# A change to a kernel

A Trainium2 kernel in raw Bass. Each change is traced through the code before it is run; then its result is given, and at the end why.

## The inputs

From the reference program:

~~~python
kernel_name = 'mk_adaln_attn_ffn_d1_seqx_r8_93ae92'
~~~

The reference program's inputs, by name, type and shape:

~~~text
x: float32 [128, 32, 128]
itok_B_0_2: int32 [128]
itok_B_0_63: int32 [128]
L0_cond_W1: float32 [128, 32]
L0_cond_b1: float32 [32]
L0_cond_v: float32 [32]
L0_attn_W_kv_down: float32 [128, 128]
L0_attn_W_k_up: float32 [128, 128]
L0_attn_W_v_up: float32 [128, 128]
L0_attn_W_q: float32 [128, 128]
L0_attn_W_q_rope: float32 [128, 32]
L0_attn_W_k_rope: float32 [128, 32]
L0_attn_W_o: float32 [128, 128]
L0_cond2_W: float32 [64, 128, 128]
L0_cond2_b: float32 [64, 128]
L0_ffn_gate_w: float32 [64, 128]
L0_ffn_gate_bias: float32 [64]
L0_ffn_We_gate: float32 [64, 128, 64]
L0_ffn_We_up: float32 [64, 128, 64]
L0_ffn_We_down: float32 [64, 64, 128]
L0_ffn_Ws_gate: float32 [128, 64]
L0_ffn_Ws_up: float32 [128, 64]
L0_ffn_Ws_down: float32 [64, 128]
~~~

## The kernel

This version passes the check below. Parts that the changes do not touch are left out, as marked.

~~~python
import numpy as np
import concourse.bass as bass
from concourse import mybir
from concourse.alu_op_type import AluOpType as ALU
from contextlib import ExitStack
F32 = mybir.dt.float32
F32R = mybir.dt.float32r
I32 = mybir.dt.int32
ACT = mybir.ActivationFunctionType
AX = mybir.AxisListType.X
P = 128
D = 128
SEQ = 32
NSEQ = 128
HEADS, HD = 16, 8
ROPE = 32
TOK = 512
NBLK = NSEQ * SEQ // TOK
TILES = TOK // P
SPT = P // SEQ
SPB = TOK // SEQ
CATS = 64
E, F = 64, 64
GROUPS, PER_GROUP, TOP_GROUPS, TOP_K = 8, 8, 4, 8
ROUTE_SCALE = 2.5
NPAIR = E // 2
UNITS = NPAIR + 1
ATT_SCALE = 1.0 / float(np.sqrt(HD + ROPE))
MASKED = -1.0e30
HG = 4
NG = HEADS // HG
VC = HD + 1
W_COLS, W_TOTAL = {}, 0
# ... lines 34 to 37 left out
C_COLS, C_TOTAL = {}, 0
# ... lines 39 to 41 left out
def shape_constants():
    c = np.zeros((P, C_TOTAL), np.float32)
    def col(name):
        a, w = C_COLS[name]
        return c[:, a:a + w]
    p = np.arange(P)
    j = (p % SEQ)[:, None]
    l = np.arange(SEQ)[None, :]
    col("ident")[:] = np.eye(P)
    col("head_of_group")[:] = (p % 32 // HD)[:, None] == np.arange(HG)
    col("group")[:] = (p // 32)[:, None] == np.arange(NG)
    col("causal")[:] = np.where(l <= j, 0.0, MASKED)
    col("side")[:] = np.sign(l - j)
# ... lines 55 to 66 left out
def adaln_attention_moe(nc, x_tok, x_feat, prompt, cats, cond_w, cond_b, weights, consts, gate_bias,
                        we_gate, we_up, we_down, ws_gu, ws_down, out):
    ctx = ExitStack()
    with ctx:
        def sb(name, shape, dt=F32):
            return ctx.enter_context(nc.sbuf_tensor(name, shape, dt))
        def sem(name):
            return ctx.enter_context(nc.semaphore(name))
        w = sb("w", [P, W_TOTAL])
        c = sb("c", [P, C_TOTAL])
        W = {n: w[:, a:a + k] for n, (a, k) in W_COLS.items()}
        C = {n: c[:, a:a + k] for n, (a, k) in C_COLS.items()}
        with ExitStack() as early:
            def sb_early(name, shape):
                return early.enter_context(nc.sbuf_tensor(name, shape, F32))
            wg_raw, wu_raw = sb_early("wg_raw", [P, UNITS, P]), sb_early("wu_raw", [P, NPAIR, P])
            wd_raw = sb_early("wd_raw", [P, UNITS, D])
            x_early = sb_early("x_early", [P, 6, TOK])
            spread_p = sb_early("spread_p", [P, 2, TOK])
        wg_lo, wu_lo = sb("wg_lo", [P, UNITS, P], F32R), sb("wu_lo", [P, NPAIR, P], F32R)
        wd_lo = sb("wd_lo", [P, UNITS, D], F32R)
        hid_hi, hid_lo = sb("hid_hi", [P, 3, TOK], F32R), sb("hid_lo", [P, 3, TOK], F32R)
        c_hi1, c_lo1 = sb("c_hi1", [P, TOK], F32R), sb("c_lo1", [P, TOK], F32R)
        wg_hi, wu_hi = sb("wg_hi", [P, UNITS, P], F32R), sb("wu_hi", [P, NPAIR, P], F32R)
        wd_hi = sb("wd_hi", [P, UNITS, D], F32R)
        k_w, v_w = sb("k_w", [P, D]), sb("v_w", [P, D])
        rope_w = sb("rope_w", [P, P])
        vrep = sb("vrep", [P, TILES, SEQ])
        gbias = sb("gbias", [P, E])
        cat_row = sb("cat_row", [CATS, NSEQ], I32)
        cat_bias = sb("cat_bias", [P, NSEQ])
        xf = sb("xf", [P, TOK])
        s_t = sb("s_t", [P, TILES, HEADS * SEQ])
        small = sb("small", [P, 16])
        h_feat = sb("h_feat", [P, TOK])
        q_grp = sb("q_grp", [P, NG, TOK])
        k_blk = sb("k_blk", [P, HG, TOK])
        wcat = k_blk[:, :, :].rearrange("p a b -> p (a b)").rearrange("p (s h) -> p s h", h=D)
        v_blk = sb("v_blk", [P, TILES, SPT, NG, HG * VC])
        pt_sb = sb("pt_sb", [P, 2, NG * P])
        rot = pt_sb[0:2 * ROPE]
        rope_sum = sb("rope_sum", [2 * ROPE, TOK])
        k_rope = sb("k_rope", [ROPE, TOK])
        rope_mask = sb("rope_mask", [P, TILES, SEQ])
        head_max = sb("head_max", [P, TILES, HEADS])
        rden = sb("rden", [P, TILES, HEADS])
        att = sb("att", [P, TILES, HEADS, HD])
        att_feat = h_feat
        x2_next = sb("x2_next", [P, TOK])
        c2_tok = att[:, :, :, :].rearrange("p t h d -> p (t h d)")
        c2 = sb("c2", [P, TOK])
        score = sb("score", [P, TILES, E])
        biased = sb("biased", [P, TILES, E])
        rt = sb("rt", [P, 3, TILES * E])
        best = sb("best", [P, TILES, 8])
        cw = sb("cw", [P, TILES, E])
        cw_feat = sb("cw_feat", [2 * E, TOK // 2])
        c_hi = [sb("c_hi0", [P, TOK], F32R), c_hi1]
        c_lo = [sb("c_lo0", [P, TOK], F32R), c_lo1]
        NCW = 4
        NH = 3
        cwb = sb("cwb", [P, NCW, TOK])
        act_w = sb("act_w", [P, NH, TOK])
        hid = sb("hid", [P, NH, TOK])
        y = sb("y", [P, TOK])
        xf_in = [x_early[:, i, :] for i in range(4)] + [cwb[:, i, :] for i in range(4)]
        xt_in = [x_early[:, 4, :], x_early[:, 5, :], act_w[:, 2, :], hid[:, 2, :], y[:, :]] \
            + [x_early[:, i, :] for i in range(3)]
        pooled = [h_feat[:, :]] + [k_blk[:, i, :] for i in range(4)] + [act_w[:, 2, :], y[:, :], hid[:, 2, :]]
        wcat_first = cwb[:, :, :].rearrange("p a b -> p (a b)").rearrange("p (s h) -> p s h", h=D)
        pool_pt = [spread_p[:, i, :].rearrange("p (t s j) -> p t s j", t=TILES, s=SPT) for i in range(2)]
        tiles32 = "p a (n l) -> p (a n) l"
        sel = act_w[:, 0:2, :].rearrange(tiles32, l=SEQ)
        pool_p = hid[:, 0:2, :].rearrange(tiles32, l=SEQ)
        stats = cw_feat[:, 0:8 * NSEQ // SPT].rearrange("p (k n) -> p k n", k=8)
        pt_i = best[:, :, :].rearrange("p a n -> p (a n)")[:, 0:NSEQ // SPT].bitcast(I32)
        cat_table = c2[0:CATS, 0:D]
        onehot = c2[0:CATS, D:D + NSEQ]
        h_dram = nc.dram_tensor("pooled_scratch", [P, NBLK * TOK], F32).ap()
        cw_dram = nc.dram_tensor("cw_scratch", [E, NSEQ * SEQ], F32).ap()
        def bank(name):
            return ctx.enter_context(nc.psum_tensor(name, [P, 512], F32))
        A0, A1, A2 = bank("A0"), bank("A1"), bank("A2")
        G = [bank("G0"), bank("G1")]
        U = [bank("U0"), bank("U1")]
        Y = bank("Y")
        S = {}
        for name in """consts_in prompt_in cats_in x_in0 x_in1 x_in2 xt_in0 xt_in1 xt_in2 xt_in3 blank pt_blank
# ... lines 155 to 157 left out
                h_in res_in krope_in krope_ready wcat_in cw_stored y_free cwb_in0 cwb_in1 cwb_in2 cwb_in3
                q_ps rope_ps k_ps q_ready rot_ready rope_summed k_ready v_ps v_ready rope_score_ps rope_mask_ready
                score_tile_ps biased_tile sub_tile prob_tile probT_ps probT_ready av_ps att_ready attT_ps attT_ready
                wo_ps x2_ready c2tok_ps c2tok_ready c2_ps c2_ready gate_ps tanh_gate score_ready biased_ready cw_ready cwT_ps cwT_ready
                dve_chain c_hi_ready c_lo_ready x2_moved gate_done silu_done up_done weighted hid_ready hi_ready
# ... lines 163 to 166 left out
        AHEAD = 5
        STEPS = 33
        EXPS = 10
        LENT = EXPS - AHEAD + 1
        OVER = 4
        Y_STORED = 3
        X2_MOVED = 9
        def steps_in(p, b, last=False):
            if last or b is None:
                return [(p + AHEAD, b)] if b is not None and p + AHEAD < STEPS else []
            return [(p + AHEAD, b)] if p + AHEAD < STEPS else [(p + AHEAD - STEPS, b + 1)]
        def pipeline(unit):
            for b in range(NBLK):
                following = b + 1 if b + 1 < NBLK else None
                for p in range(UNITS):
                    unit(b, p, b % 2, following, b == NBLK - 2, b > 0)
        def opening(blk):
            return isinstance(blk, int) and blk == 0
        def gate_bank(p):
            return A0 if p == LENT else U[0] if p == NPAIR else G[p % 2]
        def up_bank(p):
            return A2 if p == LENT else U[p % 2]
        def wait(eng, name, value):
            if not (isinstance(value, int) and value <= 0):
                eng.wait_ge(S[name], value)
        POOLED = [(0, 1), (1, 4), (4, 8)]
        NSPLIT = 24
        BEFORE_UNITS = 17
        SPLIT_UNITS = range(11, 11 + NSPLIT + 1 - BEFORE_UNITS)
        CHAIN = 25
        CWT = 31
        ROUND, LOW = 22, 30
        ROUTE_FULL = {22: [0], 23: [2], 24: [4], 25: [6, 7], 26: [9], 27: [11], 28: [13], 29: [15]}
        ROUTE_HALF = {23: 1, 24: 3, 25: 5, 26: 8, 27: 10, 28: 12, 29: 14}
        WARM_BLANK = 14
        WARM = {9: 4, 12: 2, 13: 2, 14: 2, 15: 2, 21: 24}
        def half_tile(i):
            k, m = divmod(i, 3)
            part = slice(4 * k, 4 * k + 4)
            return tuple(a[:, part, :].rearrange("p a b -> p (a b)")
                         for a in ((wg_hi, wg_lo, wg_raw), (wu_hi, wu_lo, wu_raw), (wd_hi, wd_lo, wd_raw))[m])
        block = ctx.enter_context(nc.Block())
        @block.sync
        def _(sp):
            sp.dma_start(c[:, :], consts).then_inc(S["consts_in"], 16)
            sp.dma_start(w[:, :], weights).then_inc(S["consts_in"], 16)
            sp.dma_start(xf_in[0], x_feat[:, bass.ts(0, TOK)]).then_inc(S["x_in0"], 16)
            sp.dma_start(pt_i, prompt).then_inc(S["prompt_in"], 16)
            sp.dma_start(xt_in[0].rearrange("p (t d) -> p t d", d=D), x_tok[:, 0:TILES, :]).then_inc(S["xt_in0"], 16)
            for i in range(1, NBLK):
                if i == 4:
                    sp.dma_start(cat_row[:, :], cats.to_broadcast([CATS, NSEQ])).then_inc(S["cats_in"], 16)
                    sp.dma_start(cat_table, cond_b).then_inc(S["cats_in"], 16)
                    sp.dma_start(gbias[:, :], gate_bias.to_broadcast([P, E])).then_inc(S["cats_in"], 16)
                sp.dma_start(xf_in[i], x_feat[:, bass.ts(i, TOK)]).then_inc(S["x_in1" if i < 4 else "x_in2"], 16)
            def weight_load(i):
                k, m = divmod(i, 3)
                src = (we_gate, we_up, we_down)[m][:, bass.ts(k, TOK)]
                sp.dma_start(half_tile(i)[2], src).then_inc(w_in[i], 16)
            def token_load(i, name):
                sp.dma_start(xt_in[i].rearrange("p (t d) -> p t d", d=D), x_tok[:, bass.ts(i, TILES), :])\
                    .then_inc(S[name], 16)
            kinds = []
            def attention_loads(p, blk):
# ... lines 231 to 242 left out
                elif 13 <= p < 17:
                    if p == 13 and opening(blk):
                        sp.wait_ge(S["hidden_ps"], 3)
                    elif p == 13:
                        sp.wait_ge(S["score_tile_ps"], blk * TILES + TILES)
                    for s in range(4 * (p - 13), 4 * (p - 13) + 4):
                        sp.dma_start((wcat_first if opening(blk) else wcat)[:, s, :], cond_w[bass.ds(kinds[s] * D, D), :]).then_inc(S["wcat_in"], 16)
                elif p == 21 and not (isinstance(blk, int) and blk == NBLK - 1):
                    sp.wait_ge(S["wo_ps"], blk + 1)
# ... lines 252 to 280 left out
            def unit_loads(b, p, par, following, last, prev):
                for step, blk in steps_in(p, following, last):
                    attention_loads(step, blk)
                if p < NPAIR:
                    sp.wait_ge(S["weighted"], b * NPAIR + (NPAIR + p - NCW + 1))
                    if p == 0:
                        sp.sem_inc(S["load_turn"], 1)
                        sp.wait_ge(S["c2tok_ps"], b + 1)
                        sp.wait_ge(S["cw_stored"], (b + 1) * 32)
                    sp.sem_inc(S["load_turn"], 1)
                    src = cw_dram[2 * p:2 * p + 2, bass.ds(b * TOK, TOK)].unsqueeze(0).to_broadcast([F, 2, TOK])
                    sp.dma_start(cwb[:, p % NCW, :], src).then_inc(cwb_in[p % NCW], 16)
            pipeline(unit_loads)
            sp.wait_ge(S["h_in"], 16 * (NBLK - 1))
            sp.wait_ge(S["y_free"], 16 * NBLK + 16)
        @block.scalar
        def _(act):
            def turned_probs(t, blk):
                act.wait_ge(S["probT_ps"], blk * TILES + t + 1)
                if t >= 2:
                    act.wait_ge(S["av_ps"], blk * TILES + t - 1)
                nc.scalar.copy(pt_sb[:, t % 2, :], (G[1] if opening(blk) else A1)[:, :]).then_inc(S["probT_ready"], 1)
            def attention_step(p, blk):
                if 1 <= p < 5:
                    if p == 1:
                        act.wait_ge(S["q_ps"], blk + 1)
                    nc.scalar.mul(q_grp[:, p - 1, :], A2[:, :], C["group"][:, p - 1:p]).then_inc(S["q_ready"], 1)
                elif 5 <= p < 9:
                    s = p - 5
                    if s == 0:
                        act.wait_ge(S["v_ps"], blk + 1)
                    for r in range(HG):
                        src = A0[32 * s:32 * s + 32, :].rearrange("p (t c r d) -> p t c r d", t=TILES, c=NG, r=HG)
                        dst = v_blk[32 * r:32 * r + 32, :, s, :, r * VC:r * VC + HD]
                        last = nc.scalar.copy(dst, src[:, :, :, r, :])
                    last.then_inc(S["v_ready"], 1)
                elif p == EXPS and opening(blk):
                    for t in range(TILES):
                        act.wait_ge(S["sub_tile"], t + 1)
                        nc.scalar.activation(s_t[:, t, :], s_t[:, t, :], ACT.Exp, scale=ATT_SCALE)\
                            .then_inc(S["prob_tile"], 1)
                        if t >= 1:
                            turned_probs(t - 1, 0)
                    turned_probs(TILES - 1, 0)
                elif p == EXPS:
                    for t in range(TILES):
                        act.wait_ge(S["sub_tile"], blk * TILES + t + 1)
                        nc.scalar.activation(s_t[:, t, :], s_t[:, t, :], ACT.Exp, scale=ATT_SCALE)\
                            .then_inc(S["prob_tile"], 1)
                        if t == 2 and not opening(blk):
                            rounded(blk - 1, p - AHEAD)
                elif 12 <= p < 16 and not opening(blk):
                    turned_probs(p - 12, blk)
                elif p == 17:
                    act.wait_ge(S["attT_ps"], blk + 1)
                    nc.scalar.copy(att_feat[:, :], A1[:, :]).then_inc(S["attT_ready"], 1)
                elif p == 19:
                    act.wait_ge(S["c2tok_ps"], blk + 1)
                    nc.scalar.copy(c2_tok, A1[:, :]).then_inc(S["c2tok_ready"], 1)
                elif p == 21:
                    act.wait_ge(S["gate_ps"], blk + 1)
                    nc.scalar.activation(score[:, :, :].rearrange("p t e -> p (t e)"), A2[:, 0:TILES * E], ACT.Tanh,
                                         scale=0.5).then_inc(S["tanh_gate"], 1)
                    act.wait_ge(S["tanh_gate"], blk + 1)
                    nc.scalar.activation(score[:, :, :].rearrange("p t e -> p (t e)"),
                                         score[:, :, :].rearrange("p t e -> p (t e)"), ACT.Copy, bias=0.5,
                                         scale=0.5).then_inc(S["score_ready"], 1)
                elif p == CWT:
                    act.wait_ge(S["cwT_ps"], blk + 1)
                    wait(act, "cw_stored", blk * 32)
                    nc.scalar.copy(cw_feat[:, :], A0[:, 0:TOK // 2]).then_inc(S["cwT_ready"], 1)
                elif p == CWT + 1:
                    dst = cw_dram[:, bass.ds(blk * TOK, TOK)].rearrange("e (u two n) -> e u two n", two=2, n=P)
# ... lines 354 to 357 left out
            def round_input(blk, par):
                if not opening(blk):
                    act.wait_ge(S["gate_done"], (blk - 1) * UNITS + 1)
                act.wait_ge(S["c2_ready"], blk + 1)
                nc.scalar.copy(c_hi[par][:, :], c2[:, :]).then_inc(S["c_hi_ready"], 1)
            def split(i):
                if i < NSPLIT:
                    act.wait_ge(w_in[i], 16)
                    hi, lo, raw = half_tile(i)
                    nc.scalar.copy(hi, raw).then_inc(S["split_hi"], 1)
                else:
                    act.wait_ge(S["ws_in"], 32)
                    nc.scalar.copy(wg_hi[:, NPAIR, :], wg_raw[:, NPAIR, :])
                    nc.scalar.copy(wd_hi[0:F, NPAIR, :], wd_raw[0:F, NPAIR, :]).then_inc(S["split_hi"], 1)
            act.sem_inc(S["y_free"], 16)
            act.wait_ge(S["blank"], 1)
            nc.scalar.activation(small[:, :], small[:, :], ACT.Tanh).then_inc(S["blank"], 1)
            def pool_hidden(g):
                act.wait_ge(S["hidden_ps"], g + 1)
                n = P * (POOLED[g][1] - POOLED[g][0])
                nc.scalar.activation(s_t[:, g, 0:n], (A0, G[0], U[1])[g][:, 0:n], ACT.Tanh, bias=W["b1"])\
                    .then_inc(S["tanh_done"], 1)
            def pool_exp(g):
                act.wait_ge(S["pool_sub"], g + 1)
                part = pool_p[:, TILES * POOLED[g][0]:TILES * POOLED[g][1], :]
                nc.scalar.activation(part, part, ACT.Exp).then_inc(S["pool_exp"], 1)
            def pooled_out(i):
                act.wait_ge(S["pooled_ps"], i + 1)
                if i == 1:
                    act.wait_ge(S["score_tile_ps"], TILES)
                nc.scalar.copy(pooled[i], Y[:, :]).then_inc(S["pooled_ready"], 1)
                act.wait_ge(S["pooled_ready"], i + 1)
                act.dma_start(h_dram[:, bass.ts(i, TOK)], pooled[i]).then_inc(S[f"h_stored{i}"], 16)
            act.wait_ge(S["consts_in"], 32)
            pool_hidden(0)
# ... lines 393 to 402 left out
            act.wait_ge(S["pooled_ps"], 1)
            nc.scalar.copy(h_feat[:, :], A0[:, :]).then_inc(S["pooled_ready"], 1)
            split(0)
            split(1)
            for p in range(UNITS):
# ... lines 408 to 414 left out
                elif p == EXPS:
                    pool_exp(2)
                    act.wait_ge(S["cat_ps"], 1)
                    nc.scalar.copy(cat_bias[:, :], Y[:, 0:NSEQ]).then_inc(S["cat_read"], 1)
                    split(4)
                    split(5)
# ... lines 421 to 436 left out
            def silu(b, p):
                act.wait_ge(S["gate_done"], b * UNITS + p + 1)
                if p < NPAIR:
                    nc.scalar.activation(gate_bank(p)[:, :], gate_bank(p)[:, :], ACT.Silu).then_inc(S["silu_done"], 1)
                else:
                    act.wait_ge(S["hid_ready"], b * UNITS + p - NH + 1)
                    nc.scalar.activation(act_w[0:F, p % NH, :], gate_bank(p)[0:F, :], ACT.Silu)\
                        .then_inc(S["silu_done"], 1)
            def rounded(b, p):
                act.wait_ge(S["hid_ready"], b * UNITS + p + 1)
                n = P if p < NPAIR else F
                nc.scalar.copy(hid_hi[0:n, p % NH, :], hid[0:n, p % NH, :]).then_inc(S["hi_ready"], 1)
            def unit(b, p, par, following, last, prev):
                steps = steps_in(p, following, last)
                lent = following is not None and p in (LENT, LENT + 1)
                silu(b, p)
                if not lent:
                    if p > 0:
                        rounded(b, p - 1)
                    elif prev:
                        rounded(b - 1, UNITS - 1)
                for step, blk in steps:
                    attention_step(step, blk)
                    if step == ROUND:
                        round_input(blk, 1 - par)
                if lent and p == LENT + 1:
                    rounded(b, p - 1)
                if p == Y_STORED and prev:
                    act.wait_ge(S["y_ready"], b + 1)
                    act.dma_start(out[:, bass.ds(b * TOK - TOK, TOK)], y[:, :]).then_inc(S["y_free"], 16)
                if not prev and p in SPLIT_UNITS:
                    split(BEFORE_UNITS + p - SPLIT_UNITS[0])
                if p == 0 and not prev:
                    pooled_out(7)
                if p == X2_MOVED and not prev:
                    act.wait_ge(S["h_stored6"], 16)
                if p == X2_MOVED:
                    act.wait_ge(S["y_free"], b * 16 + 16)
                    nc.scalar.copy(y[:, :], x2_next[:, :]).then_inc(S["x2_moved"], 1)
            for p in range(AHEAD):
                attention_step(p, 1)
            pooled_out(5)
            pooled_out(6)
            pipeline(unit)
            rounded(NBLK - 1, UNITS - 1)
            act.wait_ge(S["y_ready"], NBLK + 1)
            act.dma_start(out[:, bass.ts(NBLK - 1, TOK)], y[:, :]).then_inc(S["y_free"], 16)
        @block.gpsimd
        def _(pool):
            def rope_add(blk):
                pool.wait_ge(S["rot_ready"], blk + 1)
                nc.gpsimd.tensor_add(rope_sum[:, :], rot[:, 0, :], rot[:, 1, :]).then_inc(S["rope_summed"], 1)
            def attention_step(p, blk):
                if 6 <= p < 10:
                    t = p - 6
                    pool.wait_ge(S["biased_tile"], blk * TILES + t + 1)
                    s = s_t[:, t, :].rearrange("p (h k) -> p h k", k=SEQ)
                    nc.gpsimd.tensor_sub(s, s, head_max[:, t, :].unsqueeze(2).to_broadcast([P, HEADS, SEQ]))\
                        .then_inc(S["sub_tile"], 1)
                elif p == 20:
                    pool.wait_ge(S["score_ready"], blk + 1)
                    nc.gpsimd.tensor_add(biased[:, :, :], score[:, :, :],
                                         gbias[:, :].unsqueeze(1).to_broadcast([P, TILES, E])).then_inc(S["biased_ready"], 1)
            def split(i):
                pool.wait_ge(S["split_hi"], i + 1)
                if i < NSPLIT:
                    hi, lo, raw = half_tile(i)
                    nc.gpsimd.tensor_sub(lo, raw, hi.bitcast(F32)).then_inc(S["split_lo"], 1)
                else:
                    nc.gpsimd.tensor_sub(wg_lo[:, NPAIR, :], wg_raw[:, NPAIR, :], wg_hi[:, NPAIR, :].bitcast(F32))
                    nc.gpsimd.tensor_sub(wd_lo[0:F, NPAIR, :], wd_raw[0:F, NPAIR, :],
                                         wd_hi[0:F, NPAIR, :].bitcast(F32)).then_inc(S["split_lo"], 1)
            for i in range(2):
                last = nc.gpsimd.memset(pool_pt[i], 0.0)
            last.then_inc(S["pt_blank"], 1)
            nc.gpsimd.memset(v_blk[:, :, :, :, :], 0.0).then_inc(S["setup"], 1)
            pool.wait_ge(S["setup"], 1)
            v_ones = v_blk[:, :, :, :, :].rearrange("p t s c m -> p (t s c) m")
            for r in range(HG):
                last = nc.gpsimd.memset(v_ones[32 * r:32 * r + 32, :, r * VC + HD:r * VC + VC], 1.0)
            last.then_inc(S["setup"], 1)
            rope_add(0)
# ... lines 519 to 532 left out
            def unit(b, p, par, following, last, prev):
                pool.wait_ge(S["hi_ready"], b * UNITS + p + 1)
                n = P if p < NPAIR else F
                nc.gpsimd.tensor_sub(hid_lo[0:n, p % NH, :], hid[0:n, p % NH, :],
                                     hid_hi[0:n, p % NH, :].bitcast(F32)).then_inc(S["lo_ready"], 1)
                if not prev and p in SPLIT_UNITS:
                    split(BEFORE_UNITS + p - SPLIT_UNITS[0])
                for step, blk in steps_in(p, following, last):
                    if step == 1:
                        rope_add(blk)
                    attention_step(step, blk)
            pipeline(unit)
        @block.vector
        def _(dve):
            steps = [0]
            def chain(ins, blk):
                steps[0] += 1
                ins.then_inc(S["dve_chain"], 1)
                dve.wait_ge(S["dve_chain"], blk * CHAIN + steps[0])
            def rotate(blk):
                dve.wait_ge(S["rope_ps"], blk + 1)
                for i in range(2):
                    rows = slice(2 * ROPE * i, 2 * ROPE * (i + 1))
                    last = nc.vector.tensor_mul(
                        rot[:, i, :].rearrange("p (s t) -> p s t", t=SEQ),
                        A0[rows, :].rearrange("p (s t) -> p s t", t=SEQ),
                        C["rotary"][rows].unsqueeze(1).to_broadcast([2 * ROPE, SPB, SEQ]))
                last.then_inc(S["rot_ready"], 1)
            def after_chain(blk):
                dve.wait_ge(S["dve_chain"], blk * CHAIN + steps[0])
            def attention_step(p, blk):
                if p == 0:
                    steps[0] = 0
                elif 1 <= p < 5:
                    if p == 2 and opening(blk):
                        dve.wait_ge(S["rope_summed"], 1)
                        nc.vector.tensor_copy(k_rope[:, :], rope_sum[ROPE:2 * ROPE, :]).then_inc(S["krope_ready"], 1)
                    h = p - 1
                    if h == 0:
                        dve.wait_ge(S["k_ps"], blk + 1)
                    nc.vector.tensor_scalar(k_blk[:, h, :], A1[:, :], C["head_of_group"][:, h:h + 1], None, ALU.mult)\
                        .then_inc(S["k_ready"], 1)
                elif p == 5:
                    dve.wait_ge(S["rope_score_ps"], blk + 1)
                    nc.vector.tensor_add(rope_mask[:, :, :], A2[:, 0:TILES * SEQ].rearrange("p (t k) -> p t k", k=SEQ),
                                         C["causal"].unsqueeze(1).to_broadcast([P, TILES, SEQ]))\
                        .then_inc(S["rope_mask_ready"], 1)
                elif 6 <= p < 10:
                    t = p - 6
                    if t == 0:
                        dve.wait_ge(S["rope_mask_ready"], blk + 1)
                    dve.wait_ge(S["score_tile_ps"], blk * TILES + t + 1)
                    s = s_t[:, t, :].rearrange("p (h k) -> p h k", k=SEQ)
                    chain(nc.vector.tensor_add(s, (A2, A1)[t % 2][:, :].rearrange("p (h k) -> p h k", k=SEQ),
                                               rope_mask[:, t, :].unsqueeze(1).to_broadcast([P, HEADS, SEQ])), blk)
                    nc.vector.tensor_reduce(head_max[:, t, :], s, AX, ALU.max).then_inc(S["biased_tile"], 1)
                elif 13 <= p < 17:
                    t = p - 13
                    ps = (A0, A2)[t % 2][:, 0:HEADS * VC].rearrange("p (h m) -> p h m", m=VC)
                    dve.wait_ge(S["av_ps"], blk * TILES + t + 1)
                    chain(nc.vector.reciprocal(rden[:, t, :], ps[:, :, HD]), blk)
                    nc.vector.tensor_mul(att[:, t, :, :], ps[:, :, 0:HD],
                                         rden[:, t, :].unsqueeze(2).to_broadcast([P, HEADS, HD]))\
                        .then_inc(S["att_ready"], 1)
                elif p == 18:
                    wait(dve, "x2_moved", blk)
                    dve.wait_ge(S["res_in"], 16 * blk + 16)
                    dve.wait_ge(S["wo_ps"], blk + 1)
                    nc.vector.tensor_add(x2_next[:, :], A0[:, :], xf[:, :]).then_inc(S["x2_ready"], 1)
                elif p == 20:
                    dve.wait_ge(S["c2_ps"], blk + 1)
                    nc.vector.tensor_add(c2[:, :].rearrange("p (s t) -> p s t", t=SEQ),
                                         A0[:, :].rearrange("p (s t) -> p s t", t=SEQ),
                                         cat_bias[:, bass.ds(blk * SPB, SPB)].unsqueeze(2).to_broadcast([P, SPB, SEQ]))\
                        .then_inc(S["c2_ready"], 1)
                elif p in ROUTE_FULL:
                    for step in ROUTE_FULL[p]:
                        routing(step, blk)
            def attention_half_step(p, blk):
                if p in ROUTE_HALF:
                    routing(ROUTE_HALF[p], blk)
            flat = biased[:, :, :].rearrange("p t (g e) -> p (t g) e", e=PER_GROUP)
            TG = TILES * GROUPS
            rest = rt[:, 0, :].rearrange("p (t e) -> p t e", e=E)
            TAKEN, NO_SCORE = -3.0e38, 3.0e38
            def sorted_pair(level, which):
                width, at = PER_GROUP >> (level + 1), TG * (PER_GROUP - (PER_GROUP >> level))
                return rt[:, which, at:at + TG * width].rearrange("p (n w) -> p n w", w=width)
            def merge(level):
                width = PER_GROUP >> (level + 1)
                v, low = sorted_pair(level - 1, 0), sorted_pair(level - 1, 1)
                nc.vector.tensor_tensor(sorted_pair(level, 0), v[:, :, 0:width], v[:, :, width:2 * width], ALU.max)
                nc.vector.tensor_tensor(sorted_pair(level, 1), v[:, :, 0:width], v[:, :, width:2 * width], ALU.min)
                return nc.vector.tensor_tensor(others(level), low[:, :, 0:width], low[:, :, width:2 * width], ALU.max)
            def others(level):
                width = PER_GROUP >> (level + 1)
                return rt[:, 2, 0:TG * width].rearrange("p (n w) -> p n w", w=width)
            def routing(step, blk):
                if step not in (0, 6, 8, 11, 12):
                    after_chain(blk)
                group_score, group_left = rt[:, 2, 64:64 + TG], rt[:, 2, 128:128 + TG]
                if step == 0:
                    dve.wait_ge(S["biased_ready"], blk + 1)
                    a, b = flat[:, :, 0:PER_GROUP // 2], flat[:, :, PER_GROUP // 2:PER_GROUP]
                    nc.vector.tensor_tensor(sorted_pair(0, 0), a, b, ALU.max)
                    last = nc.vector.tensor_tensor(sorted_pair(0, 1), a, b, ALU.min)
                elif step in (1, 3):
# ... lines 640 to 670 left out
                elif step == 15:
# ... lines 672 to 674 left out
                    nc.vector.tensor_mul(cw[:, :, :], rest, small[:, 4:4 + TILES].unsqueeze(2)
                                         .to_broadcast([P, TILES, E])).then_inc(S["cw_ready"], 1)
                    assert steps[0] == CHAIN, steps[0]
                    return
# ... lines 679 to 683 left out
            def setup(ins):
                pool_steps[0] += 1
                ins.then_inc(S["pool_chain"], 1)
                dve.wait_ge(S["pool_chain"], pool_steps[0])
# ... lines 688 to 690 left out
            def tiles_of(a, g):
                return a[:, TILES * POOLED[g][0]:TILES * POOLED[g][1]]
            def over_row(a, g):
                return tiles_of(a, g).unsqueeze(2).to_broadcast([P, TILES * (POOLED[g][1] - POOLED[g][0]), SEQ])
            def select(first, last):
                n = TILES * (last - first)
                return nc.vector.tensor_tensor(
                    sel[:, TILES * first:TILES * last, :], C["side"].unsqueeze(1).to_broadcast([P, n, SEQ]),
                    target[:, TILES * first:TILES * last].unsqueeze(2).to_broadcast([P, n, SEQ]), ALU.is_equal)
            def pool_scores(g):
                n = SEQ * TILES * (POOLED[g][1] - POOLED[g][0])
                part = tiles_of(pool_p, g)
                dve.wait_ge(S["score_ps"], g + 1)
                setup(nc.vector.scalar_tensor_tensor(
                    part, tiles_of(sel, g), MASKED, (A1, U[0], G[0])[g][:, 0:n].rearrange("p (n l) -> p n l", l=SEQ),
                    ALU.mult, ALU.add))
                setup(nc.vector.tensor_reduce(tiles_of(largest, g), part, AX, ALU.max))
                nc.vector.tensor_sub(part, part, over_row(largest, g)).then_inc(S["pool_sub"], 1)
            def pool_weights(g):
                part = tiles_of(pool_p, g)
                dve.wait_ge(S["pool_exp"], g + 1)
                setup(nc.vector.tensor_reduce(tiles_of(total, g), part, AX, ALU.add))
                setup(nc.vector.tensor_mul(tiles_of(total, g), tiles_of(total, g), tiles_of(count[1], g)))
                setup(nc.vector.reciprocal(tiles_of(largest, g), tiles_of(total, g)))
                nc.vector.tensor_mul(part, part, over_row(largest, g)).then_inc(S["pool_prob"], 1)
                dve.wait_ge(S["pool_prob"], g + 1)
            def spread(i):
                if i >= 2:
                    dve.wait_ge(S["pooled_ps"], i - 1)
                for s in range(SPT):
                    rows = slice(SEQ * s, SEQ * s + SEQ)
                    last = nc.vector.transpose(pool_pt[i % 2][rows, :, s, :], pool_p[rows, bass.ts(i, TILES), :])
                last.then_inc(S["pool_spread"], 1)
# ... lines 724 to 763 left out
            def rest_of_input(blk, par):
                dve.wait_ge(S["c_hi_ready"], blk + 1)
                nc.vector.tensor_sub(c_lo[par][:, :], c2[:, :], c_hi[par][:, :].bitcast(F32)).then_inc(S["c_lo_ready"], 1)
# ... lines 767 to 775 left out
            def total(blk):
                dve.wait_ge(S["down_done"], blk * UNITS + UNITS)
                dve.wait_ge(S["x2_moved"], blk + 1)
                nc.vector.tensor_add(y[:, :], Y[:, :], y[:, :]).then_inc(S["y_ready"], 1)
            def unit(b, p, par, following, last, prev):
# ... lines 781 to 793 left out
                if p < NPAIR:
                    dve.wait_ge(S["up_done"], b * NPAIR + p + 1)
                    dve.wait_ge(S["weighted"], (b + 1) * NPAIR + p + 1)
                else:
                    dve.wait_ge(S["down_done"], b * UNITS + p - NH + 1)
                n, up = (P, up_bank(p)[:, :]) if p < NPAIR else (F, gate_bank(p)[F:2 * F, :])
                nc.vector.tensor_mul(hid[0:n, p % NH, :], act_w[0:n, p % NH, :], up).then_inc(S["hid_ready"], 1)
                for step, blk in now:
# ... lines 802 to 807 left out
            total(NBLK - 1)
        @block.tensor
        def _(pe):
            def mm(dst, lhsT, rhs, **k):
                k.setdefault("start", True)
                k.setdefault("stop", True)
                return nc.tensor.matmul(dst, lhsT, rhs, **k)
            def first_products(blk):
                if opening(blk):
                    pe.wait_ge(S["folded"], 1)
                    pe.wait_ge(S["pool_sub"], 1)
                    pe.wait_ge(S["pooled_ready"], 1)
                else:
                    pe.wait_ge(S["h_in"], blk * 16)
                wait(pe, "cwT_ready", blk)
                mm(A0[:, :], rope_w[:, :], h_feat[:, :]).then_inc(S["rope_ps"], 1)
                mm(A2[:, :], W["q"], h_feat[:, :]).then_inc(S["q_ps"], 1)
                mm(A1[:, :], k_w[:, :], h_feat[:, :]).then_inc(S["k_ps"], 1)
            def value_products(blk):
                pe.wait_ge(S["rot_ready"], blk + 1)
                for t in range(TILES):
                    last = mm(A0[:, bass.ts(t, P)], h_feat[:, bass.ts(t, P)], v_w[:, :])
                last.then_inc(S["v_ps"], 1)
            def attention_step(p, blk):
                if p == STEPS - 1:
                    if not (isinstance(blk, int) and blk in (0, NBLK - 1)):
                        first_products(blk + 1)
                elif p == 2 and opening(blk):
                    value_products(blk)
                elif p == 5:
                    if not opening(blk):
                        value_products(blk)
                    pe.wait_ge(S["q_ready"], blk * NG + NG)
                    if opening(blk):
                        pe.wait_ge(S["krope_ready"], 1)
                    else:
                        pe.wait_ge(S["krope_in"], blk * 16)
                    for s in range(SPB):
                        t, r = divmod(s, SPT)
                        last = mm(A2[32 * r:32 * r + 32, bass.ts(t, SEQ)], rope_sum[0:ROPE, bass.ts(s, SEQ)],
                                  k_rope[:, bass.ts(s, SEQ)])
                    last.then_inc(S["rope_score_ps"], 1)
                elif p in (6, 8):
                    for t in (p - 6, p - 5):
                        if t == 0:
                            pe.wait_ge(S["rope_mask_ready"], blk + 1)
                            pe.wait_ge(S["k_ready"], blk * HG + HG)
                        elif t >= 2:
                            pe.wait_ge(S["biased_tile"], blk * TILES + t - 1)
                        for g in range(NG):
                            for r in range(SPT):
                                tok = bass.ts(t * SPT + r, SEQ)
                                last = mm((A2, A1)[t % 2][32 * r:32 * r + 32, bass.ts(g, P)], q_grp[:, g, tok], k_blk[:, :, tok])
                        last.then_inc(S["score_tile_ps"], 1)
                if 12 <= p < 16:
                    t = p - 12
                    pe.wait_ge(S["prob_tile"], blk * TILES + t + 1)
                    if t > 0:
                        pe.wait_ge(S["probT_ready"], blk * TILES + t)
                    elif not opening(blk):
                        pe.wait_ge(S["biased_tile"], blk * TILES + TILES)
                    for g in range(NG):
                        last = nc.tensor.transpose((G[1] if opening(blk) else A1)[:, bass.ts(g, P)], s_t[:, t, bass.ts(g, P)], C["ident"])
                    last.then_inc(S["probT_ps"], 1)
                if 13 <= p < 17:
                    t = p - 13
                    pe.wait_ge(S["probT_ready"], blk * TILES + t + 1)
                    if t == 0:
                        if opening(blk):
                            pe.wait_ge(S["v_ready"], TILES)
                        else:
                            pe.wait_ge(S["weighted"], blk * NPAIR + LENT + 1)
                    elif t == 1 and opening(blk):
                        pe.wait_ge(S["biased_tile"], TILES - 1)
                    elif t == 1:
                        pe.wait_ge(S["hid_ready"], (blk - 1) * UNITS + LENT + 1)
                    elif t >= 2:
                        pe.wait_ge(S["att_ready"], blk * TILES + t - 1)
                    for g in range(NG):
                        for r in range(SPT):
                            last = mm((A0, A2)[t % 2][32 * r:32 * r + 32, bass.ts(g, HG * VC)],
                                      pt_sb[:, t % 2, g * P + 32 * r:g * P + 32 * r + 32], v_blk[:, t, r, g, :])
                    last.then_inc(S["av_ps"], 1)
                elif p == 17:
                    pe.wait_ge(S["att_ready"], blk * TILES + TILES)
                    for t in range(TILES):
                        last = nc.tensor.transpose(A1[:, bass.ts(t, P)], att[:, t, :, :].rearrange("p h d -> p (h d)"),
                                                   C["ident"])
                    last.then_inc(S["attT_ps"], 1)
                elif p == 18:
                    pe.wait_ge(S["attT_ready"], blk + 1)
                    mm(A0[:, :], W["o"], att_feat[:, :]).then_inc(S["wo_ps"], 1)
                elif p == 19:
                    pe.wait_ge(S["x2_ready"], blk + 1)
                    pe.wait_ge(S["wcat_in"], blk * (16 * SPB) + 16 * SPB)
                    for s in range(SPB):
                        t, r = divmod(s, SPT)
                        last = mm(A1[32 * r:32 * r + 32, bass.ts(t, D)], x2_next[:, bass.ts(s, SEQ)],
                                  (wcat_first if opening(blk) else wcat)[:, s, :])
                    last.then_inc(S["c2tok_ps"], 1)
                elif p == 20:
                    pe.wait_ge(S["c2tok_ready"], blk + 1)
                    for t in range(TILES):
                        last = nc.tensor.transpose(A0[:, bass.ts(t, P)], c2_tok[:, bass.ts(t, D)], C["ident"])
                    last.then_inc(S["c2_ps"], 1)
                elif p == 21:
                    pe.wait_ge(S["c2_ready"], blk + 1)
                    for t in range(TILES):
                        last = mm(A2[:, bass.ts(t, E)], c2[:, bass.ts(t, P)], W["gate"])
                    last.then_inc(S["gate_ps"], 1)
                elif p == CWT:
# ... lines 919 to 927 left out
            first, width = W_COLS["k"][0], 2 * D + 2 * ROPE
            mm(A2[:, 0:width], W["kvT"], w[:, first:first + width]).then_inc(S["fold_ps"], 1)
            def warm(n):
                for _ in range(n):
                    mm(U[1][:, 0:P], C["ident"], C["ident"])
            def pool_hidden(g):
                first, last = POOLED[g]
                pe.wait_ge(S[f"x_in{g}"], 16 * (last - first))
                for i in range(first, last):
                    for t in range(TILES):
                        ins = mm((A0, G[0], U[1])[g][32 * t:32 * t + 32, bass.ts(i - first, P)], W["w1"],
                                 xf_in[i][:, bass.ts(t, P)])
                ins.then_inc(S["hidden_ps"], 1)
            def pool_scores(g):
                n = POOLED[g][1] - POOLED[g][0]
                pe.wait_ge(S["tanh_done"], g + 1)
                dst = (A1, U[0], G[0])[g][:, 0:P * n].rearrange("p (i t l) -> p i t l", t=TILES, l=SEQ)
                hidden = s_t[:, g, 0:P * n].rearrange("p (i n) -> p i n", n=P)
                for t in range(TILES):
                    for s in range(SPT):
                        last = mm(dst[32 * s:32 * s + 32, :, t, :], vrep[:, t, :], hidden[:, :, bass.ts(s, SEQ)])
                last.then_inc(S["score_ps"], 1)
# ... lines 950 to 979 left out
            for p in range(STEPS):
# ... lines 981 to 985 left out
                elif p == 9:
                    pe.wait_ge(S["onehot_ready"], 1)
                    mm(Y[:, 0:NSEQ], cat_table, onehot).then_inc(S["cat_ps"], 1)
                elif p == 18:
                    pool_out(1)
# ... lines 991 to 1002 left out
            def three(dst, w_hi, w_lo, m_hi, m_lo, first, final):
                mm(dst, w_hi, m_hi, start=first, stop=False)
                mm(dst, w_lo, m_hi, start=False, stop=False)
                return mm(dst, w_hi, m_lo, start=False, stop=final)
            def down(b, p):
                n = P if p < NPAIR else F
                pe.wait_ge(S["lo_ready"], b * UNITS + p + 1)
                if b == 0 and p % 4 == 0:
                    pe.wait_ge(S["split_lo"], 3 * (p // 4) + 3 if p < NPAIR else NSPLIT + 1)
                if p == 0:
                    if b == 0:
                        pe.wait_ge(S["pooled_ready"], NBLK)
                    pe.wait_ge(S["y_ready"], b + 1)
                three(Y[:, :], wd_hi[0:n, p, :], wd_lo[0:n, p, :], hid_hi[0:n, p % NH, :], hid_lo[0:n, p % NH, :],
                      p == 0, p == UNITS - 1).then_inc(S["down_done"], 1)
            def unit(b, p, par, following, last, prev):
                if p == 0:
                    pe.wait_ge(S["c_lo_ready"], b + 1)
                if b == 0 and p % 4 == 0:
                    pe.wait_ge(S["split_lo"], 3 * (p // 4) + 2 if p < NPAIR else NSPLIT + 1)
                if p == LENT:
                    if following is not None:
# ... lines 1025 to 1027 left out
                else:
                    pe.wait_ge(S["weighted"], (b + 1) * NPAIR + (p - 3 if p == LENT + 2 else p - 1))
                three(gate_bank(p)[:, :], wg_hi[:, p, :], wg_lo[:, p, :], c_hi[par][:, :], c_lo[par][:, :], True, True)\
                    .then_inc(S["gate_done"], 1)
# ... lines 1032 to 1035 left out
                if p < NPAIR:
                    if p == LENT:
                        if following is not None:
                            pe.wait_ge(S["biased_tile"], following * TILES + TILES)
                    elif p >= 2:
                        pe.wait_ge(S["hid_ready"], b * UNITS + (p - 3 if p == LENT + 2 else p - 1))
                    elif p == 0 and prev:
                        pe.wait_ge(S["hid_ready"], b * UNITS)
# ... lines 1044 to 1053 left out
def kernel(x, itok_B_0_2, itok_B_0_63, L0_cond_W1, L0_cond_b1, L0_cond_v, L0_attn_W_kv_down, L0_attn_W_k_up,
# ... lines 1055 to 1059 left out
    def swapped(a):
        a = np.asarray(a)
        return np.concatenate([a, a[:, ROPE // 2:], a[:, :ROPE // 2]], 1)
    def experts_in(a):
        a = np.asarray(a).reshape(NPAIR, 2, D, F)
        return np.ascontiguousarray(np.transpose(a, (2, 0, 3, 1)).reshape(D, E * F))
    def experts_out(a):
        a = np.asarray(a).reshape(NPAIR, 2, F, D)
        return np.ascontiguousarray(np.transpose(a, (2, 1, 0, 3)).reshape(2 * F, NPAIR * D))
    tokens = np.asarray(x).reshape(NSEQ * SEQ, D)
    arrays = {
# ... lines 1071 to 1076 left out
        "weights": np.concatenate([np.asarray(a) for a in (
            np.asarray(L0_attn_W_kv_down).T, L0_attn_W_q, L0_attn_W_k_up, L0_attn_W_v_up, swapped(L0_attn_W_k_rope),
            L0_attn_W_o, swapped(L0_attn_W_q_rope), L0_cond_W1, np.tile(np.asarray(L0_cond_b1), TILES)[:, None],
            np.tile(np.asarray(L0_cond_v), TILES)[:, None], np.asarray(L0_ffn_gate_w).T)], 1),
# ... lines 1081 to 1090 left out
    for name, a in arrays.items():
        a = np.ascontiguousarray(a)
        feeds[f"in_{name}"] = a
        args.append(nc.dram_tensor(f"in_{name}", a.shape, mybir.dt.from_np(a.dtype), kind="ExternalInput").ap())
    result = nc.dram_tensor("out_feat", (D, NSEQ * SEQ), F32, kind="ExternalOutput").ap()
# ... lines 1096 to 1099 left out
~~~

## The check

Each version is built for the chip and then run in the instruction-level simulator with its race detector on. The run must end, and the outputs must be finite and agree with the reference within bounds. A version can fail by a data race, a semaphore race, a deadlock, NaN or inf, wrong values, a read of memory that it has not written, or a refusal by the build. The simulator fills memory that was never written with NaN and refuses most reads of bytes that still belong to an earlier tile. The race detector takes semaphore waits and drains, with what follows from them, as order. Queue order serves between TensorE's matmuls and transposes, except in the row-tile case below; on another engine it does not order a compute instruction's write after an earlier compute instruction's read, whatever the distance. It also counts as data races, when nothing orders them, two engines on one PSUM bank and 32-partition quadrant, reads included; two matmuls from different row tiles of one tiling mode into one bank and quadrant; and two Pool instructions in which different Q7 cores both read or both write the same 16 partitions, the cores being counted from each operand's start partition. A wait on an engine's compute instruction covers its earlier compute instructions. Most reads of SBUF or PSUM bytes last written under another tensor's name are refused, padding included.

## Change 1, to the kernel above

~~~diff
--- before.py
+++ after.py
@@ -96,10 +96,10 @@
         cat_row = sb("cat_row", [CATS, NSEQ], I32)
         cat_bias = sb("cat_bias", [P, NSEQ])
         xf = sb("xf", [P, TOK])
-        s_t = sb("s_t", [P, TILES, HEADS * SEQ])
+        s_t = sb("s_t", [P, NG, TILES * HG * SEQ])
         small = sb("small", [P, 16])
         h_feat = sb("h_feat", [P, TOK])
-        q_grp = sb("q_grp", [P, NG, TOK])
+        q_sb = sb("q_sb", [P, TOK])
         k_blk = sb("k_blk", [P, HG, TOK])
         wcat = k_blk[:, :, :].rearrange("p a b -> p (a b)").rearrange("p (s h) -> p s h", h=D)
         v_blk = sb("v_blk", [P, TILES, SPT, NG, HG * VC])
@@ -108,7 +108,7 @@
         rope_sum = sb("rope_sum", [2 * ROPE, TOK])
         k_rope = sb("k_rope", [ROPE, TOK])
         rope_mask = sb("rope_mask", [P, TILES, SEQ])
-        head_max = sb("head_max", [P, TILES, HEADS])
+        head_max = sb("head_max", [P, NG, TILES * HG])
         rden = sb("rden", [P, TILES, HEADS])
         att = sb("att", [P, TILES, HEADS, HD])
         att_feat = h_feat
@@ -304,7 +304,7 @@
                 if 1 <= p < 5:
                     if p == 1:
                         act.wait_ge(S["q_ps"], blk + 1)
-                    nc.scalar.mul(q_grp[:, p - 1, :], A2[:, :], C["group"][:, p - 1:p]).then_inc(S["q_ready"], 1)
+                        nc.scalar.copy(q_sb[:, :], A2[:, :]).then_inc(S["q_ready"], 1)
                 elif 5 <= p < 9:
                     s = p - 5
                     if s == 0:
@@ -491,7 +491,7 @@
                     t = p - 6
                     pool.wait_ge(S["biased_tile"], blk * TILES + t + 1)
                     s = s_t[:, t, :].rearrange("p (h k) -> p h k", k=SEQ)
-                    nc.gpsimd.tensor_sub(s, s, head_max[:, t, :].unsqueeze(2).to_broadcast([P, HEADS, SEQ]))\
+                    nc.gpsimd.tensor_sub(s, s, head_max[:, t, :].unsqueeze(2).to_broadcast([P, TILES * HG, SEQ]))\
                         .then_inc(S["sub_tile"], 1)
                 elif p == 20:
                     pool.wait_ge(S["score_ready"], blk + 1)
@@ -582,10 +582,11 @@
                     if t == 0:
                         dve.wait_ge(S["rope_mask_ready"], blk + 1)
                     dve.wait_ge(S["score_tile_ps"], blk * TILES + t + 1)
-                    s = s_t[:, t, :].rearrange("p (h k) -> p h k", k=SEQ)
-                    chain(nc.vector.tensor_add(s, (A2, A1)[t % 2][:, :].rearrange("p (h k) -> p h k", k=SEQ),
-                                               rope_mask[:, t, :].unsqueeze(1).to_broadcast([P, HEADS, SEQ])), blk)
-                    nc.vector.tensor_reduce(head_max[:, t, :], s, AX, ALU.max).then_inc(S["biased_tile"], 1)
+                    s = s_t[:, t, :].rearrange("p (t h k) -> p t h k", h=HG, k=SEQ)
+                    chain(nc.vector.tensor_add(s, (A2, A1)[t % 2][:, :].rearrange("p (t h k) -> p t h k", h=HG, k=SEQ),
+                                               rope_mask[:, :, :].unsqueeze(2).to_broadcast([P, TILES, HG, SEQ])), blk)
+                    nc.vector.tensor_reduce(head_max[:, t, :], s_t[:, t, :].rearrange("p (n k) -> p n k", k=SEQ), AX, ALU.max)\
+                        .then_inc(S["biased_tile"], 1)
                 elif 13 <= p < 17:
                     t = p - 13
                     ps = (A0, A2)[t % 2][:, 0:HEADS * VC].rearrange("p (h m) -> p h m", m=VC)
@@ -837,7 +838,7 @@
                 elif p == 5:
                     if not opening(blk):
                         value_products(blk)
-                    pe.wait_ge(S["q_ready"], blk * NG + NG)
+                    pe.wait_ge(S["q_ready"], blk + 1)
                     if opening(blk):
                         pe.wait_ge(S["krope_ready"], 1)
                     else:
@@ -848,26 +849,28 @@
                                   k_rope[:, bass.ts(s, SEQ)])
                     last.then_inc(S["rope_score_ps"], 1)
                 elif p in (6, 8):
-                    for t in (p - 6, p - 5):
-                        if t == 0:
-                            pe.wait_ge(S["rope_mask_ready"], blk + 1)
-                            pe.wait_ge(S["k_ready"], blk * HG + HG)
-                        elif t >= 2:
-                            pe.wait_ge(S["biased_tile"], blk * TILES + t - 1)
-                        for g in range(NG):
-                            for r in range(SPT):
-                                tok = bass.ts(t * SPT + r, SEQ)
-                                last = mm((A2, A1)[t % 2][32 * r:32 * r + 32, bass.ts(g, P)], q_grp[:, g, tok], k_blk[:, :, tok])
-                        last.then_inc(S["score_tile_ps"], 1)
+                    pair = (p - 6, p - 5)
+                    if p == 6:
+                        pe.wait_ge(S["rope_mask_ready"], blk + 1)
+                        pe.wait_ge(S["k_ready"], blk * HG + HG)
+                    else:
+                        pe.wait_ge(S["biased_tile"], blk * NG + 2)
+                    for s in range(SPB):
+                        t, r = divmod(s, SPT)
+                        for g in pair:
+                            rows = slice(32 * g, 32 * g + 32)
+                            last = mm((A2, A1)[g % 2][32 * r:32 * r + 32, bass.ts(t, P)], q_sb[rows, bass.ts(s, SEQ)],
+                                      k_blk[rows, :, bass.ts(s, SEQ)], tile_position=(32 * g, 32 * r))
+                    last.then_inc(S["score_tile_ps"], 2)
                 if 12 <= p < 16:
                     t = p - 12
-                    pe.wait_ge(S["prob_tile"], blk * TILES + t + 1)
+                    pe.wait_ge(S["prob_tile"], blk * NG + NG)
                     if t > 0:
                         pe.wait_ge(S["probT_ready"], blk * TILES + t)
                     elif not opening(blk):
                         pe.wait_ge(S["biased_tile"], blk * TILES + TILES)
                     for g in range(NG):
-                        last = nc.tensor.transpose((G[1] if opening(blk) else A1)[:, bass.ts(g, P)], s_t[:, t, bass.ts(g, P)], C["ident"])
+                        last = nc.tensor.transpose((G[1] if opening(blk) else A1)[:, bass.ts(g, P)], s_t[:, g, bass.ts(t, P)], C["ident"])
                     last.then_inc(S["probT_ps"], 1)
                 if 13 <= p < 17:
                     t = p - 13
~~~

### Trace

1. Hunks in order.
   - `s_t` becomes `[P, NG, TILES * HG * SEQ]`, [128, 4, 512], the same size. `q_grp` [P, 4, 512] becomes `q_sb` [P, 512]. `head_max` becomes [P, 4, 16], the same size.
   - ACT step 1: one copy of A2 into `q_sb`, with `q_ready` +1 per block instead of +4.
   - Pool steps 6 to 9: the broadcast shape is respelled, still 16 by 32.
   - DVE steps 6 to 9: a 4-D add with all of `rope_mask`, and a reduce over 16 runs of 32.
   - PE step 5: the `q_ready` wait is now `blk + 1`.
   - PE steps 6 and 8: scores are taken per head group, with row tile 32g and banks A2/A1. `score_tile_ps` goes up by 2.
   - PE steps 12 to 15: the wait becomes `prob_tile >= blk * NG + NG`, and the transposes read `s_t[:, g, bass.ts(t, P)]`.

2. Space. `q_sb` takes 2 KiB per partition where `q_grp` took 8 KiB, and `s_t` and `head_max` keep their sizes. Space shrinks, so this closes.

3. `q_sb`. Its writer is `nc.scalar.copy(q_sb[:, :], A2[:, :])` after `q_ps >= blk + 1`. Its readers on PE come after `q_ready >= blk + 1` at step 5. For blk 0 the value is 1 and one increment exists; for blk 1 it is 2. Could the next block's copy overwrite `q_sb` under its readers? The copy waits on `q_ps`, incremented by a matmul that PE issues after the previous block's score matmuls, and matmuls complete in program order. The rewrite is therefore ordered.

4. Arithmetic of the scores. For g = 2, s = 5: t = 1, r = 1, `rows` is 64 to 96, the stationary operand is `q_sb[64:96, 160:192]` with M = 32, and the moving operand is `k_blk[64:96, :, 160:192]`, 4 by 32 = 128 columns. The output is A2[32:64, 128:256]. `k_blk` is masked by `head_of_group`, so column h*32 + l holds head h of group 2. The former mask by `group` on q is replaced by taking only 32 contraction rows. The values agree with the old ones, now indexed [g][t, h, l].

5. Row tiles. Do two row tiles meet in one bank and quadrant? At step 6, A2 is written only from row tile 0 and A1 only from row tile 32. At step 8, A2 takes row tile 64 and A1 row tile 96. Between them stands `pe.wait_ge(S["biased_tile"], blk * NG + 2)`. DVE's second `biased_tile` increment follows its waits on `score_tile_ps` and its reads of A2 and A1. Before step 6, A2 held the rope scores, closed by `rope_mask_ready`, and A1 held the k product, closed by `k_ready >= blk * HG + HG`. The tiles do not meet. The position (32g, 32r) matches the operand start partitions, which the Trainium skill (TensorE: Matmul & The Clock Gate) requires.

6. The increment by 2. DVE waits for `blk * TILES + t + 1`. After step 6 the count is 2, enough for t = 0 and 1; after step 8 it is 4. The increment sits on the last matmul, g = 1 or 3 with s = 15, and the same skill page says that matmuls complete in program order, so it covers the other row tile. The Trainium skill's front page gives compute increments as 1. Whether the builder objects to 2 on a matmul is not settled by a printed line, so a small doubt stays.

7. DVE and Pool operands. The add reads one PSUM input and one SBUF input, each a partition dim plus at most three free dims. `rope_mask[:, :, :].unsqueeze(2)` gives [128, 4, 4, 32] with a zero step over heads, so each t gets its own mask. `rope_mask_ready` is waited on at t = 0, which covers all tiles because one instruction writes the whole buffer. `chain` makes DVE wait for the add before the reduce. `head_max` for group t is 16 maxima, and Pool subtracts them after `biased_tile`. These agree.

8. The transposes. Token tile t now needs columns t*128 to t*128+127 of all four groups, so the wait for four exponentials is needed for the data. The question is whether ACT delivers four `prob_tile` increments before it needs anything from PE's step 12. For later blocks the branch is `elif p == EXPS:`, which runs four exponentials, with only `rounded(blk - 1, p - AHEAD)` between, and `turned_probs` comes at steps 12 to 15. Four increments come first there, so that path closes.

9. The opening block uses the other branch, `elif p == EXPS and opening(blk):`, which the diff leaves alone. Its loop by hand for blk = 0:
   - t = 0: wait `sub_tile >= 1`, Exp of `s_t[:, 0, :]`, `prob_tile` = 1; no `turned_probs`.
   - t = 1: wait `sub_tile >= 2`, Exp, `prob_tile` = 2; then `if t >= 1: turned_probs(t - 1, 0)`, that is `turned_probs(0, 0)`, whose first line is `act.wait_ge(S["probT_ps"], 0 * 4 + 0 + 1)`, so `probT_ps >= 1`.
   - t = 2 and t = 3, which would bring `prob_tile` to 3 and 4, lie behind that wait in ACT's stream.

10. PE's side for blk = 0, step 12, t = 0: `pe.wait_ge(S["prob_tile"], blk * NG + NG)` is `prob_tile >= 4`. Only after it come the four transposes and `last.then_inc(S["probT_ps"], 1)`. The old line asked for `blk * TILES + t + 1` = 1, which ACT had met before its own wait. Now PE needs 4 while ACT has given 2, and ACT needs `probT_ps` = 1 while PE has given 0.

11. Can another increment break the circle? In the printed code `prob_tile` is incremented only by the two Exp loops, both on ACT, and `probT_ps` only by the step 12 to 15 transposes on PE. Both engines run in order past a semaphore wait, so neither can skip ahead. The setup loops that call the opening steps are partly left out, but the branch tests `opening(blk)`, its body passes 0 to `turned_probs`, and PE's `G[1] if opening(blk)` belongs to the same pass. The circle does not depend on timing.

12. Remaining places. The AV waits for the opening block, such as `biased_tile >= TILES - 1`, still cover the A2 reader of group 2. The pooling use of `s_t[:, g, 0:n]` fits because n is at most 512.

13. Weighing. No unordered access or wrong index was found before the opening probabilities. The increment of 2 and the explicit tile position are slight build doubts. The certain fault is the circle in steps 9 to 11: ACT stands at `probT_ps >= 1` after two exponentials while PE stands at `prob_tile >= 4`. The forecast is a deadlock in the first block's attention.

Verdict before the run: it deadlocks (chance of passing: 3 in 100).

### Result

The version deadlocked.

~~~text
DeadlockException: Deadlock detected!
simulate(): machine quiescent with 40 timeline(s) still parked — deadlock:
  core 0 I-3073: parked on SemWait { wait: SyncWait { sync_type: semaphore, id: 165, ant_name: Some("probT_ps"), wait_mode: sem_ge_imm, wait_value: Some(1), wait_reg: None }, receive_overhead_ns: 8 }
  core 0 I-362: parked on SemWait { wait: SyncWait { sync_type: semaphore, id: 171, ant_name: Some("wo_ps"), wait_mode: sem_ge_imm, wait_value: Some(1), wait_reg: None }, receive_overhead_ns: 0 }
  core 0 I-4682: parked on SemWait { wait: SyncWait { sync_type: semaphore, id: 117, ant_name: Some("split_hi"), wait_mode: sem_ge_imm, wait_value: Some(5), wait_reg: None }, receive_overhead_ns: 35 }
  core 0 I-5427: parked on SemWait { wait: SyncWait { sync_type: semaphore, id: 167, ant_name: Some("av_ps"), wait_mode: sem_ge_imm, wait_value: Some(1), wait_reg: None }, receive_overhead_ns: 7 }
[cut]
~~~

## Trying a fix

Steps 9 to 11 of the trace already found this fault: I-3073 parked on `probT_ps` at 1 matches ACT inside `turned_probs(0, 0)`. The other printed lines name `wo_ps`, `split_hi` and `av_ps`; the message is cut before any `prob_tile` line.

~~~diff
--- before.py
+++ after.py
@@ -320,7 +320,6 @@
                         nc.scalar.activation(s_t[:, t, :], s_t[:, t, :], ACT.Exp, scale=ATT_SCALE)\
                             .then_inc(S["prob_tile"], 1)
-                        if t >= 1:
-                            turned_probs(t - 1, 0)
-                    turned_probs(TILES - 1, 0)
+                    for t in range(TILES):
+                        turned_probs(t, 0)
                 elif p == EXPS:
                     for t in range(TILES):
~~~

ACT now gives four `prob_tile` increments before its first wait on `probT_ps`, so PE's wait for 4 can end. The four `sub_tile` increments need only the scores of steps 6 and 8, and the copies keep their order and their `av_ps` waits. No count or space changes. The remaining risk is a fault that the deadlock hid, above all a left-out line that still expects the old `q_ready` count of 4 per block; it seems small. Chance of passing: 85 in 100.

The patched version passed the check.

The run confirms the cure: with ACT's first copy behind all four exponentials the circle is gone, though the patched version was not run on a chip. The patch keeps the whole change; the overlap of exponentials and copies in the opening block was already lost to PE's wait for four. DVE also waits for `rope_mask_ready`, but PE waits for it before the scores of step 6, so this adds no new need. The forecast's doubt about `q_ready` was a guess at left-out lines, and the pass bears out no such fault.

## Why change 1 failed

The rule comes from the program's own waits: before a producer has given every piece that its consumer's wait counts, it may not wait for a signal that the consumer gives only after that wait. Before the change PE's wait for `blk * TILES + t + 1` protected the interleaved opening loop, since tile t needed only its own exponential. A chip would hang too: the Trainium skill's page on debugging hangs names an unsatisfiable set of semaphore waits as a cause.

The trace in hindsight. Steps 9 and 10 decided it, and they hold. Step 11 rests partly on left-out setup loops and says so; the parked `probT_ps` wait bears it out. The doubts in steps 6 and 13 about the increment of 2 and the explicit tile position are settled for build and simulator: the patched version keeps both in all blocks, the first included. It also keeps the 4-D add of step 7 and the four-exponential wait that step 8 closed for later blocks.

To carry over. When a new layout makes a consumer wait for all of a producer's pieces instead of one, check every branch of the producer, the first block's included, for a wait between the pieces on something that the consumer does only after its own wait.
